# A change to a kernel

A Trainium2 kernel in raw Bass. Each change is traced through the code before it is run; then its result is given, and at the end why.

## The inputs

The reference program's inputs, by name, type and shape:

~~~text
x: float32 [1, 256, 1024]
ctx_4096: float32 [1, 4096, 1024]
L0_xattn_Wq: float32 [1536, 1024]
L0_xattn_Wk: float32 [384, 1024]
L0_xattn_Wv: float32 [384, 1024]
L0_xattn_Wo: float32 [1024, 1536]
L0_attn_w_q: float32 [1024, 1024]
L0_attn_w_k: float32 [1024, 1024]
L0_attn_w_v: float32 [1024, 1024]
L0_attn_w_out: float32 [1024, 1024]
L0_ffn_route_w: float32 [8, 1024]
L0_ffn_A: float32 [8, 16, 1024]
L0_ffn_Bw: float32 [8, 1024, 16]
L1_xattn_Wq: float32 [1024, 1024]
L1_xattn_Wk: float32 [1024, 256]
L1_xattn_Wv: float32 [1024, 256]
L1_xattn_Wo: float32 [1024, 1024]
L1_attn_Wq: float32 [1024, 1024]
L1_attn_Wk: float32 [1024, 256]
L1_attn_Wv: float32 [1024, 256]
L1_attn_Wo: float32 [1024, 1024]
L1_attn_cos: float32 [1024, 32]
L1_attn_sin: float32 [1024, 32]
L1_ffn_rmsnorm_weight: float32 [1024]
L1_ffn_Wg: float32 [2752, 1024]
L1_ffn_Wu: float32 [2752, 1024]
L1_ffn_Wd: float32 [1024, 2752]
~~~

## The kernel

This version passes the check below. Parts that the changes do not touch are left out, as marked.

~~~python
from collections import namedtuple
from contextlib import ExitStack
import numpy as np
import concourse.bass as bass
from concourse import mybir
F32 = mybir.dt.float32
F32R = mybir.dt.float32r
BF16 = mybir.dt.bfloat16
ALU = mybir.AluOpType
ACT = mybir.ActivationFunctionType
AX_X = mybir.AxisListType.X
P = 128
BANK = 512
ROUND = 12582912.0
QMAX = 127.0
T, D, CTX = 256, 1024, 4096
TT, KT = T // P, D // P
FF = 2752
# ... lines 19 to 21 left out
G0 = H0 // KV0
ROWS0 = H0 * HD0 // P
KV1, HD1, G1 = 8, 32, 4
S0 = CTX + T
NS0 = S0 // P
VW = P
V1W = KV1 * HD1
E_, R = 8, 16
SHARED = """x_in const_in scales_set ident_b_set small variance deviation xn_set
    panel_in0 panel_in1 panel_in2 panel_read unit_high unit_split unit_read row_made x_added x_stats""".split()
LATENT = """stage_in0 stage_in1 stage_in2 stage_in3 stage_in4 stage_in5 stage_in6 turned x_high_set x_split xnT_set wq_high_set wq_split q_made fourth_set q_high_set q_split
    w_high_set w_split c_high_set c_split made k_high_set v_high_set bank_read
    k_sent0 k_sent1 k_sent2 v0_sent0 v0_sent1 v1_sent0 v1_sent1 ones_set tops_turned top_high_set tops_split
    tops_placed q_low_sent q_low_in xnT_sent""".split()
WHOLE = """wf_in0 wf_in1 wf_in2 topped inverted inverse_sent0 inverse_sent1 inverse_in wt_in0 wt_in1 wt_in2 wt_in3 scaled shifted
    rounded spilled0 spilled1 spilled2 spilled3""".split()
CROSS = """kv_in0 kv_in1 kv_in2 kv_in3 key_ones scored exped low_set weighed raw_set acc_read normed out_high out_split""".split()
CAUSAL = """tables_in ones_set turned xnT_high_set xnT_split mask_set rot_read rot_done v_taken
    q_turned placed_act placed_dve k_turned kT_act kT_dve scored topped exped probs_turned moved_act moved_dve
    weighed o_set o_high_set o_split""".split()
SECOND = """k_in0 k_in1 rep_in0 rep_in1 rep_in2 rep_in3 q_in0 q_in1 v_in0 v_in1 ones_set turned xnT_set q_made
    q_high_set q_low_set max_made max_read neg_set neg_turned t_high_set tops_in scored exped added weighed summed
    q_panel_in upper_set products_read sums_read inverted normed shifted o_high_set o_split""".split()
FFN = """gain_in scales_turned scales_copied scales_sent scales_in chunk_in0 chunk_in1 chunk_in2 down_in x_rounded
    ints_set turned intsT_set made gate_scaled gate_bent up_scaled mixed hid_rounded hid_set hid_turned
    hid_copied product_made product_scaled out_set out_sent""".split()
LORA = "rank_in turned xnT_act xnT_dve routed hidden_turned hiddenT_set lora_made lora_read".split()
class Flag:
    def __init__(self, semaphore):
        self.semaphore, self.total, self.base = semaphore, 0, 0
    def up(self, step=1):
        self.total += step
        return self.semaphore, step
    def at(self, n):
        return self.semaphore, self.base + n
    def now(self):
        return self.semaphore, self.total
def flags(kind, names, semaphores):
    return namedtuple(kind, names)(*[Flag(z) for z in semaphores[:len(names)]])
def follow(kind, names, earlier):
    own = flags(kind, names, [f.semaphore for f in earlier])
    for mine, before in zip(own, earlier):
        mine.total = mine.base = before.total
    return own
def panel_plan(a):
    plan = []
    def halved(name, rows, k, split):
        for half in range(2):
            for first in range(0, rows, 4):
                plan.append((a[name][half, :, first * BANK:(first + 4) * BANK], 4 * BANK, k, split))
    halved("wo0", ROWS0, P, True)
    for name in ("wq_a", "wk_a", "wv_a", "wo_a"):
        halved(name, KT, P, True)
# ... lines 75 to 85 left out
def build(nc, a, out):
# ... lines 87 to 102 left out
    with ExitStack() as ctx:
        def sb(stack, name, shape, dtype=F32, side="left"):
            return stack.enter_context(nc.sbuf_tensor(name, shape, dtype, side=side))
        def new(stage, names):
            return [ctx.enter_context(nc.semaphore(f"{stage}_{n}")) for n in names]
        psum = ctx.enter_context(nc.psum_tensor("psum", [P, 8, BANK], F32))
# ... lines 109 to 113 left out
        lora = flags("Lora", LORA, new("lora", LORA))
        ffn = flags("Ffn", FFN, new("ffn", FFN))
        x = sb(ctx, "x", [P, TT, D])
        ident = sb(ctx, "ident", [P, P])
        stats = sb(ctx, "stats", [P, TT, 2, 6])
# ... lines 119 to 124 left out
        def begin():
# ... lines 126 to 128 left out
            sp.dma_start(ident[:], a["ident"]).then_inc(*s.const_in.up(16))
            act.wait_ge(*s.const_in.at(16))
            act.activation(ident_b[:], ident[:], ACT.Copy).then_inc(*s.ident_b_set.up())
        def dve_moments():
            dve.wait_ge(*s.small.now())
            for t in range(TT):
                done = dve.bn_aggr(moments[:, t, :], stats[:, t].rearrange("p h s -> p (h s)"))
            done.then_inc(*s.small.up())
        def dve_variance(eps, factor=1.0):
            dve.wait_ge(*s.small.now())
            dve.tensor_scalar(tiny[:, 0, :], moments[:, :, 1], factor, eps, ALU.mult,
                              ALU.add).then_inc(*s.variance.up())
        def act_deviation(n):
            act.wait_ge(*s.variance.at(n))
            act.activation(tiny[:, 1, :], tiny[:, 0, :], ACT.Sqrt).then_inc(*s.deviation.up())
        def dve_inverse_root(n):
            v, sd, r, w = (tiny[:, i, :] for i in range(4))
            dve.wait_ge(*s.deviation.at(n))
            dve.reciprocal(r, sd).then_inc(*s.small.up())
            dve.wait_ge(*s.small.now())
            dve.tensor_tensor(w, v, r, ALU.mult).then_inc(*s.small.up())
            dve.wait_ge(*s.small.now())
            dve.tensor_tensor(w, w, r, ALU.mult).then_inc(*s.small.up())
            dve.wait_ge(*s.small.now())
            dve.tensor_scalar(w, w, -0.5, 1.5, ALU.mult, ALU.add).then_inc(*s.small.up())
            dve.wait_ge(*s.small.now())
# ... lines 155 to 164 stand in the diff
        def pe_turn(src, bank, i, flag):
            for j in range(2):
                for t in range(TT):
                    k, at = 2 * i + j, (j * TT + t) * P
                    done = pe.transpose(psum[:, bank, at:at + P], src(t, slice(k * P, k * P + P)), ident[:])
            done.then_inc(*flag.up())
        def pe_turn_normed(n, src, first_bank, flag):
            for t in range(TT):
                pe.wait_ge(*s.xn_set.at(TT * (n - 1) + t + 1))
                for i in range(KT // 2):
                    for j in range(2):
                        k, at = 2 * i + j, (j * TT + t) * P
                        done = pe.transpose(psum[:, first_bank + i, at:at + P], src(t, slice(k * P, k * P + P)), ident[:])
                    if t == TT - 1:
                        done.then_inc(*flag.up())
        def bank_pair(bank):
            return psum[:, bank, :].rearrange("p (j n) -> p j n", j=2)
        plan = panel_plan(a)
        panels_in = (s.panel_in0, s.panel_in1, s.panel_in2)
        panel_stack, panel = ExitStack(), []
        unit_tiles = {}
        def unit_panel(u):
            return u // 2 if u < WO1 else PANEL_WO1 + (u - WO1) // 2
        def panel_unit(p):
# ... lines 189 to 202 left out
        def sp_panel(p):
            source, width, k, _ = plan[p]
            if p == WQ1 + 3:
                sp.dma_start(q_panel[0:k, 0:width], source).then_inc(*second.q_panel_in.up(16))
                return
            if p >= 3:
                if plan[p - 3][3]:
                    sp.wait_ge(*s.unit_split.at(panel_unit(p - 3) + 2))
                elif p - 3 < WQ1:
                    sp.wait_ge(*s.panel_read.at(p - 3 - ROUTE + 1))
                else:
                    sp.wait_ge(*second.q_made.at(4 if p - 3 < WQ1 + 2 else 8))
            sp.dma_start(panel[p % 3][0:k, 0:width], source).then_inc(*panels_in[p % 3].up(16))
# ... lines 216 to 219 left out
        def act_split(u):
# ... lines 221 to 224 left out
            act.activation(unit_pair(u)[0], unit_source(u), ACT.Copy).then_inc(*s.unit_high.up())
# ... lines 226 to 229 left out
        def pe_unit(u, k, stationary, banks, last, by_rows=False):
            high_w, low_w = unit_pair(u)
            pe.wait_ge(*s.unit_split.at(u + 1))
            for r, t in [(r, t) for t in range(TT) for r in range(2)] if by_rows else [(r, t) for r in range(2) for t in range(TT)]:
                at = slice(r * BANK, (r + 1) * BANK)
                high, low, ready = stationary[k + r]
                if ready and t == 0:
                    pe.wait_ge(*ready)
# ... lines 238 to 264 left out
        def dve_add_to_x(n, t, bank):
            block = x[:, t, n * BANK:(n + 1) * BANK]
            dve.tensor_tensor(block, psum[:, bank, :], block, ALU.add).then_inc(*s.x_added.up())
            dve.wait_ge(*s.x_added.now())
            dve.bn_stats(stats[:, t, n, :], block).then_inc(*s.small.up())
        def act_output(u0, per, ahead, upto):
            for u in range(2 * per):
                if u == per - 1:
                    act.activation(tiny[:, 7, 0:1], ident[:, 0:1], ACT.Sqrt)
                if u0 + u + ahead < upto:
                    act_split(u0 + u + ahead)
        def dve_output(nth, u0, per, ahead, upto, banks):
            for u in range(2 * per):
                if u % per == per - 1:
                    for t in range(TT):
# ... lines 280 to 283 left out
                        dve_add_to_x(u // per, t, banks[TT * (u // per) + t])
                if u0 + u + ahead < upto and u < 2 * per - 1:
                    dve_split(u0 + u + ahead)
        def dve_invert_row(rows, result, turned, few, read_flag, done_flag=s.small):
            n = rows.shape[-1]
            dve.transpose(turned, rows).then_inc(*read_flag.up())
            dve.wait_ge(*read_flag.now())
            dve.reciprocal(few, turned.rearrange("p (b j) -> p b j", j=32)[:, :, 0]).then_inc(*s.small.up())
# ... lines 292 to 296 left out
        class Whole:
            def __init__(self, q, blocks, rows, turned, inverses):
                self.q, self.blocks, self.rows, self.turned, self.inverses = q, blocks, rows, turned, inverses
# ... lines 300 to 314 left out
            def tile(self, r):
                n = r % len(self.turned)
                return self.turned[n], self.wt_in[n], self.spilled[n], r // len(self.turned)
            def turned_place(self, grid, z, i, m):
                return grid[:, 2 * m:2 * m + 2, i * BANK:i * BANK + self.width_of(z, i)]
            def dve_find_top(self, m):
# ... lines 321 to 323 left out
                n, slot = z * FT + tile, m % len(self.rows)
                top = w_parts[:, tile // 4, tile % 4, part:part + 1] if z == 2 else w_top[0:height, n:n + 1]
                dve.wait_ge(*self.wf_in[slot].at(16 * (m // len(self.rows) + 1)))
                dve.tensor_reduce(top, self.rows[slot][0:height, 0:cols], AX_X, ALU.max,
# ... lines 328 to 339 left out
            def pool_multiply(self, r):
                block, z, i, m = self.pairs[r]
                width = self.width_of(z, i)
                tile, wt_in, _, times = self.tile(r)
                both = tile[:, 0:2 * width].rearrange("p (z n) -> p z n", z=2)
# ... lines 345 to 347 left out
                pool.tensor_tensor(both, both,
                                   self.inverses[block % 2][:, 0:width].unsqueeze(1).broadcast_to([P, 2, width]),
                                   ALU.mult).then_inc(*self.q.scaled.up())
            def act_shift(self, r):
# ... lines 352 to 354 left out
                act.activation(tile[:, 0:2 * z], tile[:, 0:2 * z], ACT.Copy, bias=ROUND).then_inc(*self.q.shifted.up())
            def act_round(self, r):
# ... lines 357 to 359 left out
                act.activation(tile.bitcast(BF16)[:, 0:2 * z], tile[:, 0:2 * z], ACT.Copy,
# ... lines 361 to 367 left out
            def sp_load_rows(self, m):
# ... lines 369 to 371 left out
                slot, count = m % len(self.rows), len(self.rows)
                if m >= count:
                    sp.wait_ge(*self.q.topped.at(m - count + 1))
                sp.dma_start(self.rows[slot][0:height, 0:cols],
                             a[f"ffn_w{z}"][tile * P:tile * P + height, first:first + cols]).then_inc(
                                 *self.wf_in[slot].up(16))
            def sp_load_turned(self, r):
                _, z, i, m = self.pairs[r]
                tile, wt_in, spilled, times = self.tile(r)
                width = self.width_of(z, i)
                if times:
                    sp.wait_ge(*spilled.at(16 * times))
                sp.dma_start(tile[:, 0:2 * width].rearrange("p (z n) -> p z n", z=2),
                             self.turned_place(a[f"ffn_t{z}"].rearrange("(k p) n -> p k n", p=P), z, i, m)).then_inc(
                                 *wt_in.up(16))
            def sp_spill(self, r):
                _, z, i, m = self.pairs[r]
                tile, _, spilled, _ = self.tile(r)
                width = self.width_of(z, i)
                destination = (self.turned_place(qd_dram, z, i, m) if z == 2
                               else q_dram[z, i, :, 2 * m:2 * m + 2, 0:width])
                sp.wait_ge(*self.q.rounded.at(r + 1))
                sp.dma_start(destination, tile.bitcast(BF16)[:, 0:2 * width].rearrange(
# ... lines 395 to 400 left out
            def sp_load_inverses(self, block):
                n0, _ = self.row_columns(*self.blocks[block])
                width = self.width_of(*self.blocks[block])
# ... lines 404 to 406 left out
                sp.dma_start(self.inverses[block % 2][:, 0:width],
                             inverse_dram.rearrange("n p -> (n p)")[n0 * P:n0 * P + width].partition_broadcast(P)
# ... lines 409 to 418 left out
        def latent_stage():
# ... lines 420 to 422 left out
            rows = [sb(phase, f"wf_rows{i}", [P, D]) for i in range(3)]
            turned = [sb(phase, "wf_turned", [P, 2 * BANK])]
            xnT = sb(phase, "xnT_ab", [P, KT, T])
# ... lines 426 to 428 left out
            with ExitStack() as early:
# ... lines 430 to 433 left out
                with ExitStack() as first:
                    xn = sb(first, "xn_ab", [P, TT, D])
# ... lines 436 to 447 left out
            flat = xnT.rearrange("p k n -> p (k n)")
            turned += [staged[2][:, 0:2 * BANK], flat[:, 0:2 * BANK], flat[:, 2 * BANK:4 * BANK]]
# ... lines 450 to 472 left out
            whole = Whole(whole_b, [(0, 0), (1, 0), (2, 0), (0, 1), (1, 1), (2, 1)], rows, turned, inverses)
# ... lines 474 to 510 left out
            def tensor_program():
                pe.wait_ge(*s.const_in.at(16))
                pe_turn_normed(1, lambda t, ks: xn[:, t, ks], 0, b.turned)
# ... lines 514 to 531 left out
                for n in range(NCH):
# ... lines 533 to 535 left out
                    for what, i, j, k in chunk_steps(n):
# ... lines 537 to 565 left out
                        elif what == "vmm":
# ... lines 567 to 574 left out
                            for tokens, weights in ((high, w_high), (high, w_low), (low, w_high)):
                                for o, cols in outs[0:1] if latents else outs:
                                    last = pe.matmul(o, tokens[:, k, ts], weights[:, k, cols],
                                                     start=k == 0 and tokens is high and weights is w_high,
                                                     stop=k == KT - 1 and tokens is low)
# ... lines 580 to 585 left out
                pe.transpose(psum[0:32, 0, 0:P], neg_top0[:], ident[:]).then_inc(*b.tops_turned.up())
            def act_chunk(n, half):
# ... lines 588 to 592 left out
                tile, ready = arrived("c", 2 * n + half)
                act.wait_ge(*ready)
                src = tile[:, 0:4 * CH].rearrange("p (k n) -> p k n", k=4)
                act.activation(high, src, ACT.Copy).then_inc(*b.c_high_set.up())
# ... lines 597 to 610 left out
            def act_split_query(r):
                w, ready = arrived("q", r)
                act.wait_ge(*ready)
                if r >= 3:
                    act.wait_ge(*b.q_made.at(r - 2))
                act.activation(wq[r % 3][0][:], w[:, 0:KT * P], ACT.Copy).then_inc(*b.wq_high_set.up())
            def scalar_program():
                act_deviation(1)
                act_split_query(0)
                for i in range(KT // 2):
                    act.wait_ge(*b.turned.at(i + 1))
                    act.activation(x_high[:, 2 * i:2 * i + 2, :], bank_pair(i), ACT.Copy).then_inc(*b.x_high_set.up())
                act_split_query(1)
                act_split_query(2)
                for r in range(ROWS0):
# ... lines 626 to 628 left out
                    for what, k in beside[r]:
# ... lines 630 to 632 left out
                        w, ready = arrived("w", k)
                        act.wait_ge(*ready)
                        act.activation(w_high[:, k, :], w[:], ACT.Copy).then_inc(*b.w_high_set.up())
# ... lines 636 to 638 left out
                    act.activation(q_high[0:HD0, h * T:(h + 1) * T], src[0:HD0, :], ACT.Copy)
                    if i == 0 and kv >= 2:
                        act.wait_ge(*b.q_split.at(3 * kv - 3))
                    act.activation(fourth[kv % 2][32 * i:32 * i + 32, :], src[HD0:P, :],
                                   ACT.Copy).then_inc(*b.q_high_set.up())
                    if i == 2:
                        act.wait_ge(*b.q_high_set.at(r + 1))
                        act.activation(q_high[0:HD0, last * T:(last + 1) * T], fourth[kv % 2][:],
                                       ACT.Copy).then_inc(*b.fourth_set.up())
                turn, made = 0, 0
                for n in range(NCH):
# ... lines 650 to 652 left out
                    for what, i, j, k in chunk_steps(n):
# ... lines 654 to 662 left out
                        elif what == "k":
# ... lines 664 to 670 left out
                            act.activation(k_out[i][0][0:m, 0:tiles, :], src, ACT.Copy).then_inc(*b.k_high_set.up())
# ... lines 672 to 677 left out
                        elif what == "v":
# ... lines 679 to 684 left out
                            act.activation(v0_out[i][0][:, :, 0:HD0],
                                           psum[:, both[0], 0:KV0 * HD0].rearrange("p (h d) -> p h d", h=KV0),
                                           ACT.Copy).then_inc(*b.v_high_set.up())
                act.wait_ge(*b.tops_turned.at(1))
                act.activation(top_high[:], psum[0:32, 0, 0:P], ACT.Copy).then_inc(*b.top_high_set.up())
            def vector_program():
# ... lines 691 to 693 left out
                for t in range(TT):
                    for h in range(2):
                        dve.bn_stats(stats[:, t, h, :], x[:, t, h * BANK:(h + 1) * BANK]).then_inc(*s.small.up())
                dve_layernorm(1, [xn[:, t, :] for t in range(TT)])
# ... lines 698 to 701 left out
                for i in range(KT // 2):
                    dve.tensor_copy(xnT[:, 2 * i:2 * i + 2, :], bank_pair(i)).then_inc(*b.xnT_set.up())
# ... lines 704 to 796 left out
            def sync_program(some):
                nonlocal loaded, read
                def load(n):
                    what, i = order[n]
                    if earlier[n] is not None:
                        before, e = earlier[n]
                        if before == "q":
                            sp.wait_ge(*b.wq_split.at(e + 1))
                        elif before == "w":
# ... lines 806 to 914 left out
        def cross_stage():
# ... lines 916 to 980 left out
            def scalar_program():
# ... lines 982 to 990 left out
                def outputs_high(kv):
                    act.wait_ge(*c.normed.at(kv + 1))
                    act.activation(q_high[:, kv * G0 * T:kv * G0 * T + WIDE], raw[:, 0:WIDE],
                                   ACT.Copy).then_inc(*c.out_high.up())
                def take_raw(n):
                    kv = n // NS0
                    for half in range(2):
# ... lines 998 to 1001 left out
                        act.activation(raw[0:HD0, cols], psum[0:HD0, 4 + half, :], ACT.Copy).then_inc(*c.raw_set.up())
# ... lines 1003 to 1148 left out
        def causal_stage(name, f, norm, heads, kv_heads, hd, scale, interleaved, cos_dram, sin_dram, units, ahead, upto,
# ... lines 1150 to 1154 left out
            xn = sb(phase, f"xn_{name}", [P, TT, D])
# ... lines 1156 to 1174 left out
            before = s.x_added.total
# ... lines 1176 to 1182 left out
            def tensor_program():
# ... lines 1184 to 1186 left out
                def scores(h):
# ... lines 1188 to 1203 left out
                    for z, rows, bank in both:
                        pe.matmul(psum[:, bank, 0:P], qT[rows, z // per, 0:P], kT[rows, block, 0:P], start=False, stop=True,
                                  skip_group_check=True)
                    for z, rows, bank in both:
                        pe.matmul(psum[:, bank, P:3 * P], qT[rows, z // per, P:T], kT[rows, block, :], start=False,
                                  stop=True, skip_group_check=True).then_inc(*f.scored.up())
                def turn_probs(h):
# ... lines 1211 to 1213 left out
                    for i in range(3):
                        done = pe.transpose(psum[:, 4 + h % 2, i * P:(i + 1) * P],
                                            probs[h % 4][:, i * P:(i + 1) * P], ident[:])
# ... lines 1217 to 1239 left out
                pe_turn_normed(norm, lambda t, ks: xn[:, t, ks], 4, f.turned)
# ... lines 1241 to 1291 left out
            def scalar_program():
                def placed(i):
                    act.wait_ge(*f.q_turned.at(i + 1))
                    act.activation(qT[:, 2 * i:2 * i + 2, :], bank_pair(i), ACT.Copy).then_inc(*f.placed_act.up())
                def split(u):
                    if u < upto:
                        act_split(u)
                act_deviation(norm)
                for i in range(KT // 2):
                    act.wait_ge(*f.turned.at(i + 1))
                    act.activation(xnT_high[:, 2 * i:2 * i + 2, :], bank_pair(4 + i),
                                   ACT.Copy).then_inc(*f.xnT_high_set.up())
                if ahead == 3:
                    split(u_q + 2)
                act.wait_ge(*f.tables_in.at(48))
                act.activation(mask_b[:], mask, ACT.Copy).then_inc(*f.mask_set.up())
                for u in range(8):
                    split(u_q + u + ahead)
                if wide:
                    for u in range(8):
                        split(u_k + u + ahead)
# ... lines 1313 to 1316 left out
                    for u in range(8):
                        split(units[2] + u + ahead)
                        if u % 4 == 3:
                            act.wait_ge(*s.unit_read.at(units[2] + u + 1))
                            for t in range(TT):
                                act.activation(v[:, t, u // 4 * BANK:(u // 4 + 1) * BANK],
                                               psum[:, u // 4 * 2 + t, :], ACT.Copy).then_inc(*f.v_taken.up())
                else:
                    for u in range(4):
                        split(u_k + u + ahead)
# ... lines 1327 to 1329 left out
                    for t in range(TT):
                        act.activation(v[:, t, :], psum[:, 6 + t, 0:KW], ACT.Copy).then_inc(*f.v_taken.up())
                    placed(2)
                for i in range(0, KW // P // 2, 2):
                    act.wait_ge(*f.k_turned.at(i + 1))
                    act.activation(kT[:, 2 * i:2 * i + 2, :], bank_pair(4 + i), ACT.Copy).then_inc(*f.kT_act.up())
                beside()
                for h in range(0, heads + 6, 2):
                    if 0 <= h - 4 < heads:
# ... lines 1339 to 1342 left out
                        act.activation(probsT[m % 8][:], psum[:, 4, 0:3 * P], ACT.Copy).then_inc(*f.moved_act.up())
# ... lines 1344 to 1353 left out
                    if h >= 6 and (h - 4) % per == 0:
                        n = (h - 4) // per - 1
                        act.wait_ge(*f.o_set.at(n + 1))
                        act.activation(oT_high[:, n, :], o[:, n % 2, :], ACT.Copy).then_inc(*f.o_high_set.up())
                act_output(u_o, KT // 2, ahead, upto)
            def vector_program():
# ... lines 1360 to 1387 left out
                def split(u):
                    if u < upto:
                        dve_split(u)
# ... lines 1391 to 1400 left out
                dve_layernorm(norm, [xn[:, t, :] for t in range(TT)])
# ... lines 1402 to 1407 left out
                if ahead == 3:
                    split(u_q + 2)
                for u in range(8):
                    split(u_q + u + ahead)
# ... lines 1412 to 1414 left out
                if wide:
                    for u in range(8):
                        split(u_k + u + ahead)
# ... lines 1418 to 1424 left out
                    for u in range(8):
                        split(units[2] + u + ahead)
                else:
                    for u in range(4):
                        split(u_k + u + ahead)
# ... lines 1430 to 1468 left out
            def sync_program():
                sp.wait_ge(*s.x_added.at(before))
# ... lines 1471 to 1484 left out
        REP = 1024
# ... lines 1486 to 1497 left out
        def sp_load_keys(kv):
            rows, k = slice(kv * HD1, (kv + 1) * HD1), k_rows[kv % 2]
            if kv >= 2:
                sp.wait_ge(*second.scored.at(2 * NS1 * (kv - 1)))
            for first, source in ((0, k1_high), (HD1, k1_high), (2 * HD1, k1_low)):
                sp.dma_start(k[first:first + HD1, :].bitcast(F32), source[rows, :]).then_inc(*k_in[kv % 2].up(16))
        HALVED = 16 + 2
        def halves_of(quads):
            return quads + min(quads, HALVED)
        def sp_load_four(kv, piece):
            rows, at = slice(kv * HD1, (kv + 1) * HD1), slice(piece * REP, (piece + 1) * REP)
            if kv:
                sp.wait_ge(*second.max_made.at(halves_of(16 * (kv - 1) + 4 * (piece + 1))))
            for g in range(G1):
                sp.dma_start(k_four[piece][g * HD1:(g + 1) * HD1, :].bitcast(F32),
                             k1_high[rows, at]).then_inc(*rep_in[piece].up(16))
        def sp_load_values(pair):
            if pair >= 2:
                sp.wait_ge(*second.weighed.at(NS1 // 2 * 2 * (pair - 1)))
            sp.dma_start(v_pair[pair % 2][:],
                         v1_dram[:, :, pair * 2 * HD1:(pair + 1) * 2 * HD1]).then_inc(*v_in[pair % 2].up(16))
        def lora_stage():
            phase = ExitStack()
            xn = probs[:, 0:2, :]
            xnT = probs[:, 2:4, :].rearrange("p a (k n) -> p (a k) n", n=T)
            rank = sb(phase, "rank", [P, E_])
            chosen = sb(phase, "chosen", [P, TT, 2, E_])
            best = sb(phase, "best", [P, TT, 2])
            hidden = sb(phase, "hidden_e", [P, TT, E_ * R])
            hiddenT = sb(phase, "hiddenT_e", [P, T])
            width = E_ + E_ * R
# ... lines 1529 to 1553 stand in the diff
                            done.then_inc(*lora.lora_made.up())
            def scalar_program():
                act_deviation(3)
                for i in range(0, KT // 2, 2):
# ... lines 1558 to 1565 stand in the diff
                    dve.wait_ge(*lora.turned.at(i + 1))
                    dve.tensor_copy(xnT[:, 2 * i:2 * i + 2, :], bank_pair(4 + i)).then_inc(*lora.xnT_dve.up())
# ... lines 1568 to 1574 stand in the diff
                    dve.wait_ge(*s.small.now())
                    dve.scalar_tensor_tensor(out=ranks, in0=product[:, 0:E_], scalar=top, in1=rank[:],
                                             op0=ALU.is_equal, op1=ALU.mult).then_inc(*s.small.up())
                    dve.wait_ge(*s.small.now())
                    dve.tensor_reduce(first, ranks, AX_X, ALU.max).then_inc(*s.small.up())
                    dve.wait_ge(*s.small.now())
                    dve.tensor_scalar(weights, ranks, first, top, ALU.is_equal, ALU.mult).then_inc(*s.small.up())
                    dve.wait_ge(*s.small.now())
                    dve.tensor_tensor(hidden[:, t, :].rearrange("p (e r) -> p e r", r=R),
# ... lines 1584 to 1593 stand in the diff
                for piece in range(CTX // REP):
                    sp_load_four(0, piece)
                sp_load_keys(0)
                sp_load_values(0)
                sp_panel(WQ1 + 3)
                sp_panel(WQ1 + 1)
                sp_panel(WQ1 + 2)
            sync_program()
            vector_program()
            scalar_program()
            tensor_program()
            phase.close()
        lora_stage()
        def second_stage():
            f = second
            phase = attn1
            q_nat_high = sb(phase, "q_nat_high", [P, KV1, T], F32R)
            q_nat_low = sb(phase, "q_nat_low", [P, KV1, T], F32R)
            q_rows = [sb(phase, f"q_rows{i}", [3 * HD1 + 1, G1 * T], F32R) for i in range(2)]
            added = [sb(phase, f"added{i}", [P, G1 * T]) for i in range(4)]
            ones = sb(phase, "ones_f", [P, HD1])
            odd = sb(phase, "odd_f", [2 * HD1, G1 * T])
            inverse = sb(phase, "inverse_f", [2 * HD1, BANK])
# ... lines 1617 to 1626 left out
            xn_parts = [probs[:, t, :] for t in range(TT)]
            xnT_parts = [probs[:, 2 + i, :] for i in range(2)]
            before = s.x_added.total
# ... lines 1630 to 1641 left out
            def tensor_program():
                quads = 0
                def maxima():
# ... lines 1645 to 1655 left out
                    for g in range(G1):
# ... lines 1657 to 1660 left out
                        rows = slice(g * HD1, (g + 1) * HD1)
                        done = pe.matmul(psum[:, MAXIMA + g, :], q_nat_high[rows, kv, t * P:(t + 1) * P],
                                         k_four[piece][rows, at:at + BANK], start=True, stop=True)
                    done.then_inc(*f.max_made.up())
                    quads += 1
                def turn_tops(kv):
                    pe.wait_ge(*f.neg_set.at(kv + 1))
                    pe.transpose(psum[0:G1 * TT, MAXIMA, 0:P], neg_top1[:], ident[:]).then_inc(*f.neg_turned.up())
# ... lines 1669 to 1721 left out
                pe_turn_normed(4, lambda t, ks: xn_parts[t][:, ks], 4, f.turned)
# ... lines 1723 to 1772 left out
            def scalar_program():
                def tops(kv):
# ... lines 1775 to 1777 left out
                    act.activation(t_high[:], psum[0:G1 * TT, MAXIMA, 0:P], ACT.Copy).then_inc(*f.t_high_set.up())
                def soften(n, between=None):
                    if n >= 6:
                        act.wait_ge(*f.weighed.at(n // 2 - 2))
                        act.wait_ge(*f.added.at(n // 2 - 2))
                    for half in range(2):
                        if half and between is not None:
                            tops(between)
                        act.wait_ge(*f.scored.at(2 * n + half + 1))
                        act.activation(probs[:, n % 6, half * BANK:(half + 1) * BANK], psum[:, half, :], ACT.Exp,
                                       scale=scale).then_inc(*f.exped.up())
                def upper(kv, bank):
                    at = (bank - PRODUCTS) * BANK
                    if bank == PRODUCTS:
                        act.wait_ge(*f.weighed.at(PER * (kv + 1)))
                        if kv:
                            act.wait_ge(*f.normed.at(kv))
                    else:
                        act.wait_ge(*f.summed.at(PER * (kv + 1)))
                    act.activation(odd[:, at:at + BANK], psum[64:128, bank, :], ACT.Copy).then_inc(*f.upper_set.up())
                def move_output(kv, g):
                    if g == 0:
                        act.wait_ge(*f.normed.at(kv + 1))
                        if kv:
                            act.wait_ge(*f.o_split.at(kv))
                    act.activation(o_raw[g * HD1:(g + 1) * HD1, :],
                                   inverse[g // 2 * HD1:(g // 2 + 1) * HD1, g % 2 * T:(g % 2 + 1) * T],
                                   ACT.Copy).then_inc(*f.shifted.up())
                def outputs_high(kv):
                    act.wait_ge(*f.shifted.at(4 * kv + 4))
                    act.activation(oT_high[:, kv, :], o_raw[:], ACT.Copy).then_inc(*f.o_high_set.up())
                act_deviation(4)
                for i in range(KT // 2):
                    act.wait_ge(*f.turned.at(i + 1))
                    act.activation(xnT_parts[i // 2][:, i % 2 * 2 * T:(i % 2 + 1) * 2 * T], psum[:, 4 + i, :],
                                   ACT.Copy).then_inc(*f.xnT_set.up())
                for kv in range(KV1):
                    act.wait_ge(*f.q_made.at(kv + 1))
                    act.activation(q_nat_high[:, kv, :], psum[:, kv % 4, 0:T], ACT.Copy).then_inc(*f.q_high_set.up())
                tops(0)
                soften(0)
                soften(1)
                unit = WO1
                for pair in range(PAIRS):
                    kv, p = divmod(pair, PER)
                    if kv and p == 2:
                        upper(kv - 1, SUMS)
                    if pair + 1 < PAIRS:
                        soften(2 * pair + 2)
                    if p == PER - 1:
                        upper(kv, PRODUCTS)
                    if pair + 1 < PAIRS:
                        soften(2 * pair + 3, kv + 1 if p == 12 and kv + 1 < KV1 else None)
                    if kv and 7 <= p < 7 + G1:
                        move_output(kv - 1, p - 7)
                    elif kv and p == 7 + G1:
                        outputs_high(kv - 1)
                    if pair >= ahead_from and unit < WO1 + 2:
# ... lines 1836 to 1844 left out
            def vector_program():
                quads = 0
                def maxima():
                    nonlocal quads
                    kv, chunk, t = quad_of(quads)
                    quads += 1
                    parts = ((0, 2), (2, 4)) if quads <= HALVED else ((0, 4),)
                    for first, end in parts:
                        dve.wait_ge(*f.max_made.at(halves_of(quads) - (end < G1)))
                        dve.tensor_reduce(top1[:, first:end, t, chunk], psum[:, MAXIMA + first:MAXIMA + end, :], AX_X,
                                          ALU.max).then_inc(*f.max_read.up())
                    if quads % QUADS == 0:
                        dve.wait_ge(*f.max_read.now())
                        if kv:
                            dve.wait_ge(*f.neg_turned.at(kv))
                        dve.tensor_reduce(neg_top1[:], top1[:].rearrange("p g t c -> p (g t) c"), AX_X, ALU.max,
                                          negate=True).then_inc(*f.neg_set.up())
                def total(kv, bank, flag):
                    at = slice((bank - PRODUCTS) * BANK, (bank - PRODUCTS + 1) * BANK)
                    dve.wait_ge(*f.upper_set.at(2 * kv + bank - PRODUCTS + 1))
                    dve.tensor_tensor(odd[:, at], psum[0:64, bank, :], odd[:, at], ALU.add).then_inc(*flag.up())
                def invert(kv, half):
                    rows = slice(half * HD1, (half + 1) * HD1)
                    dve.wait_ge(*f.sums_read.at(kv + 1))
                    if kv:
# ... lines 1870 to 1876 stand in the diff
                    dve.wait_ge(*f.q_high_set.at(kv + 1))
                    dve.tensor_tensor(q_nat_low[:, kv, :], psum[:, kv % 4, 0:T], q_nat_high[:, kv, :].bitcast(F32),
                                      ALU.subtract).then_inc(*f.q_low_set.up())
                while quads < QUADS + 2:
                    maxima()
                unit = WO1
                for pair in range(PAIRS):
                    kv, p = divmod(pair, PER)
                    if p == PER - 1:
                        total(kv, PRODUCTS, f.products_read)
                    if kv and p == 2:
                        total(kv - 1, SUMS, f.sums_read)
                    while quads < quads_by(pair, 1):
                        maxima()
                    if kv and p in (3, 5):
                        invert(kv - 1, p // 2 - 1)
                    if pair >= ahead_from and unit < WO1 + 2:
                        dve_split(unit)
                        unit += 1
                total(KV1 - 1, SUMS, f.sums_read)
                invert(KV1 - 1, 0)
                invert(KV1 - 1, 1)
                dve_output(3, WO1, KT // 2, 2, WQ_B + 2, (0, 1, 4, 5))
# ... lines 1900 to 1926 left out
            def sync_program():
                def load_queries(kv):
# ... lines 1929 to 1932 left out
                    for g in range(G1):
                        rows, at = slice(g * HD1, (g + 1) * HD1), slice(g * T, (g + 1) * T)
                        for first, source in ((0, q_nat_high), (HD1, q_nat_low), (2 * HD1, q_nat_high)):
                            sp.dma_start(q[first:first + HD1, at].bitcast(F32),
                                         source[rows, kv, :].bitcast(F32)).then_inc(*q_in[kv % 2].up(16))
# ... lines 1938 to 1981 left out
        def pe_turn_scales():
            pe.transpose(psum[0:NQ, 7, 0:P], w_scale[:], ident[:]).then_inc(*ffn.scales_turned.up())
        def act_copy_scales():
            act.wait_ge(*ffn.scales_turned.at(1))
            act.activation(ws_turned[:], psum[0:NQ, 7, 0:P], ACT.Copy).then_inc(*ffn.scales_copied.up())
        def sp_chunk(i):
            width = min(BANK, FF - i * BANK)
            for which in range(2):
                tile = gate_up[i % 3][:, which, 0:KT * width].rearrange("p (k n) -> p k n", n=width)
                sp.dma_start(tile, q_dram[which, i, :, :, 0:width]).then_inc(*chunk_in[i % 3].up(16))
# ... lines 1992 to 2007 left out
        def whole_number_stage():
            phase = ExitStack()
            xn = sb(phase, "xn_h", [P, TT, D])
# ... lines 2011 to 2023 left out
            before = s.x_added.total
# ... lines 2025 to 2031 left out
            def tensor_program():
                def turn_rows(t):
# ... lines 2034 to 2037 left out
                    done.then_inc(*ffn.turned.up())
                def gate_and_up(n):
                    i, t, width, gate_bank, up_bank = shape_of(n)
# ... lines 2041 to 2047 left out
                    for which, bank in ((0, gate_bank), (1, up_bank)):
                        for k in range(KT):
                            done = pe.matmul(psum[:, bank, 0:width], intsT[:, k, t * P:(t + 1) * P],
                                             gate_up[i % 3][:, which, k * width:(k + 1) * width], start=k == 0,
                                             stop=k == KT - 1)
                        done.then_inc(*ffn.made.up())
                def turn_hidden(t):
                    for first in pieces:
                        bank = psum[:, first // 8 + 4 * t, :].bitcast(BF16).rearrange("p (k n) -> p k n", n=P)
                        pe.wait_ge(*ffn.hid_set.at(len(pieces) * t + first // 8 + 1))
                        for k in range(first, min(first + 8, FT)):
                            rows = min(P, FF - k * P)
                            done = pe.transpose(bank[0:rows, k - first, :], hid_i[t][:, k * P:k * P + rows], ident_b[:])
                        done.then_inc(*ffn.hid_turned.up())
                def project(t):
                    for n in range(2):
# ... lines 2064 to 2070 left out
                        for k in range(FT):
                            if n == 0 and k % 8 == 0:
                                pe.wait_ge(*ffn.hid_copied.at(len(pieces) * t + k // 8 + 1))
                            rows = min(P, FF - k * P)
                            done = pe.matmul(psum[:, bank, :], hid_T[t][0:rows, k * P:(k + 1) * P],
                                             down[0:rows, k, n * BANK:(n + 1) * BANK], start=k == 0,
# ... lines 2077 to 2087 left out
            def scalar_program():
# ... lines 2089 to 2092 left out
                def settle_hidden(t):
                    for first in pieces:
                        at = slice(first * P, min(FF, (first + 8) * P))
                        act.wait_ge(*ffn.hid_rounded.at(len(pieces) * t + first // 8 + 1))
                        act.activation(hid_i[t][:, at], hid[:, t, at], ACT.Copy, bias=-ROUND).then_inc(*ffn.hid_set.up())
                act_deviation(6)
                for t in range(TT):
                    act.wait_ge(*ffn.x_rounded.at(t + 1))
                    act.activation(ints[:, t, :], xn[:, t, :], ACT.Copy, bias=-ROUND).then_inc(*ffn.ints_set.up())
                    act.wait_ge(*ffn.turned.at(t + 1))
                    act.activation(intsT[:, :, t * P:(t + 1) * P],
                                   psum[:, 1 + 6 * t, :].bitcast(BF16).rearrange("p (k n) -> p k n", n=P),
                                   ACT.Copy).then_inc(*ffn.intsT_set.up())
# ... lines 2106 to 2110 left out
            def vector_program():
                def mix(n):
                    i, t, width, gate_bank, up_bank = shape_of(n)
                    at = slice(i * BANK, i * BANK + width)
                    gate, up, sc = g_part[n % 2][:, 0:width], u_part[n % 2][:, 0:width], x_scale[:, t:t + 1]
# ... lines 2116 to 2118 left out
                    dve.scalar_tensor_tensor(out=gate, in0=psum[:, gate_bank, 0:width], scalar=sc, in1=ws_g[:, at],
                                             op0=ALU.mult, op1=ALU.mult).then_inc(*ffn.gate_scaled.up())
                    dve.wait_ge(*ffn.made.at(2 * n + 2))
                    dve.scalar_tensor_tensor(out=up, in0=psum[:, up_bank, 0:width], scalar=sc, in1=ws_u[:, at],
# ... lines 2123 to 2154 left out
                def finish_rows(t):
                    for n in range(2):
                        at = slice(n * BANK, (n + 1) * BANK)
                        dve.wait_ge(*ffn.product_made.at(2 * t + n + 1))
                        dve.scalar_tensor_tensor(out=xn[:, t, at], in0=psum[:, 3 + 4 * n, :],
# ... lines 2160 to 2162 left out
                        dve.tensor_tensor(x[:, t, at], xn[:, t, at], x[:, t, at], ALU.add).then_inc(*ffn.out_set.up())
# ... lines 2164 to 2166 left out
                for t in range(TT):
                    most, sc, factor, inv = (z[:, t:t + 1] for z in (largest, x_scale, x_factor, x_inverse))
                    dve.scalar_tensor_tensor(out=xn[:, t, :], in0=x[:, t, :], scalar=moments[:, t, 0:1], in1=gain[:],
                                             op0=ALU.subtract, op1=ALU.mult).then_inc(*s.small.up())
                    dve.wait_ge(*s.small.now())
                    dve.tensor_reduce(most, xn[:, t, :], AX_X, ALU.max,
# ... lines 2173 to 2184 left out
                    dve.tensor_scalar(xn[:, t, :], xn[:, t, :], factor, ROUND, ALU.mult,
# ... lines 2186 to 2195 left out
            def sync_program():
                sp.wait_ge(*s.x_added.at(before))
# ... lines 2198 to 2217 left out
def layouts(i):
    c = np.ascontiguousarray
    P_, KT = 128, 8
    def tiled(w, width):
        k, n = w.shape
        return c(w.reshape(k // P_, P_, n // width, width).transpose(2, 1, 0, 3).reshape(n // width, P_, -1))
    def in_sets(w):
        return w.reshape(2, 4, 4, 32, 1024).transpose(0, 2, 1, 3, 4).reshape(1024, 1024)
    a = {"x": i["x"], "ident": np.eye(P_, dtype=np.float32)}
# ... lines 2227 to 2272 left out
~~~

## The check

Each version is built for the chip and then run in the instruction-level simulator with its race detector on. The run must end, and the outputs must be finite and agree with the reference within bounds. A version can fail by a data race, a semaphore race, a deadlock, NaN or inf, wrong values, a read of memory that it has not written, or a refusal by the build. The simulator fills memory that was never written with NaN and refuses most reads of bytes that still belong to an earlier tile.

## Change 1, to the kernel above

~~~diff
--- before.py
+++ after.py
@@ -155,10 +155,12 @@
             dve.tensor_tensor(r, r, w, ALU.mult).then_inc(*s.small.up())
             dve.wait_ge(*s.small.now())
             return r
-        def dve_layernorm(n, xn):
+        def dve_layernorm(n, xn, rows=None):
             dve_moments()
             dve_variance(1e-5)
             r = dve_inverse_root(n)
+            if rows is not None:
+                dve.wait_ge(*s.x_added.at(rows))
             for t in range(TT):
                 dve.tensor_scalar(xn[t], x[:, t, :], moments[:, t, 0:1], r[:, t:t + 1],
                                   ALU.subtract, ALU.mult).then_inc(*s.xn_set.up())
@@ -1529,25 +1531,30 @@
             route_w, lora_w = panel[ROUTE % 3], panel[LORA_B % 3]
             before = s.x_added.total
             def tensor_program():
+                for t, n in ((0, 0), (0, 1), (1, 0), (1, 1)):
+                    pe.wait_ge(*s.x_added.at(before - 3 + 2 * n + t if n == 0 else before - 1 + t))
+                    if (t, n) == (1, 0):
+                        pe.wait_ge(*s.x_added.at(before - 1))
+                    pe.matmul(psum[:, 2 * t + n, :], ident[:], x[:, t, n * BANK:(n + 1) * BANK], start=True, stop=False)
                 pe_turn_normed(3, lambda t, ks: xn[:, t, ks], 4, lora.turned)
                 pe.wait_ge(*lora.xnT_act.at(2))
                 pe.wait_ge(*lora.xnT_dve.at(2))
                 pe.wait_ge(*panels_in[ROUTE % 3].at(16 * (ROUTE // 3 + 1)))
                 for k in range(KT):
                     for t in range(TT):
-                        done = pe.matmul(psum[:, t, 0:width], xnT[:, k, t * P:t * P + P],
+                        done = pe.matmul(psum[:, 4 + t, 0:width], xnT[:, k, t * P:t * P + P],
                                          route_w[:, k * width:(k + 1) * width], start=k == 0, stop=k == KT - 1)
                 done.then_inc(*s.panel_read.up())
                 pe.wait_ge(*lora.routed.at(TT))
                 for t in range(TT):
-                    done = pe.transpose(psum[:, 2, t * P:(t + 1) * P], hidden[:, t, :], ident[:])
+                    done = pe.transpose(psum[:, 6, t * P:(t + 1) * P], hidden[:, t, :], ident[:])
                 done.then_inc(*lora.hidden_turned.up())
                 pe.wait_ge(*lora.hiddenT_set.at(1))
                 pe.wait_ge(*panels_in[LORA_B % 3].at(16 * (LORA_B // 3 + 1)))
-                for n in range(2):
-                    for t in range(TT):
-                        done = pe.matmul(psum[:, 4 + 2 * n + t, :], hiddenT[:, t * P:(t + 1) * P],
-                                         lora_w[:, n * BANK:(n + 1) * BANK], start=True, stop=True)
+                for t in range(TT):
+                    for n in range(2):
+                        done = pe.matmul(psum[:, 2 * t + n, :], hiddenT[:, t * P:(t + 1) * P],
+                                         lora_w[:, n * BANK:(n + 1) * BANK], start=False, stop=True)
                         if n == 1 and t == 1:
                             done.then_inc(*s.panel_read.up())
                         else:
@@ -1558,8 +1565,12 @@
                     act.wait_ge(*lora.turned.at(i + 1))
                     act.activation(xnT[:, 2 * i:2 * i + 2, :], bank_pair(4 + i), ACT.Copy).then_inc(*lora.xnT_act.up())
                 act.wait_ge(*lora.hidden_turned.at(1))
-                act.activation(hiddenT[:], psum[:, 2, 0:T], ACT.Copy).then_inc(*lora.hiddenT_set.up())
+                act.activation(hiddenT[:], psum[:, 6, 0:T], ACT.Copy).then_inc(*lora.hiddenT_set.up())
                 act.activation(tiny[:, 7, 0:1], ident[:, 0:1], ACT.Sqrt)
+                for t in range(TT):
+                    act.wait_ge(*(s.panel_read.at(2) if t else lora.lora_made.at(2)))
+                    act.activation(x[:, t, :], psum[:, 2 * t:2 * t + 2, :].rearrange("p a n -> p (a n)"),
+                                   ACT.Copy).then_inc(*s.x_added.up())
             def vector_program():
                 dve_layernorm(3, [xn[:, t, :] for t in range(TT)])
                 for i in range(1, KT // 2, 2):
@@ -1568,7 +1579,7 @@
                 for t in range(TT):
                     top, first = best[:, t, 0:1], best[:, t, 1:2]
                     ranks, weights = chosen[:, t, 0, :], chosen[:, t, 1, :]
-                    product = psum[:, t, 0:width]
+                    product = psum[:, 4 + t, 0:width]
                     dve.wait_ge(*s.panel_read.at(1))
                     dve.wait_ge(*lora.rank_in.at(16))
                     dve.tensor_reduce(top, product[:, 0:E_], AX_X, ALU.max).then_inc(*s.small.up())
@@ -1584,10 +1595,10 @@
                                       product[:, E_:width].rearrange("p (e r) -> p e r", r=R),
                                       weights.unsqueeze(2).broadcast_to([P, E_, R]),
                                       ALU.mult).then_inc(*lora.routed.up())
-                for n in range(2):
-                    for t in range(TT):
-                        dve.wait_ge(*(s.panel_read.at(2) if n == 1 and t == 1 else lora.lora_made.at(2 * n + t + 1)))
-                        dve_add_to_x(n, t, 4 + 2 * n + t)
+                for t in range(TT):
+                    for n in range(2):
+                        dve.wait_ge(*(s.panel_read.at(2) if n == 1 and t == 1 else lora.lora_made.at(2 * t + n + 1)))
+                        dve.bn_stats(stats[:, t, n, :], psum[:, 2 * t + n, :]).then_inc(*s.small.up())
             def sync_program():
                 sp.wait_ge(*s.x_added.at(before))
                 sp.dma_start(rank[:], a["rank"]).then_inc(*lora.rank_in.up(16))
@@ -1870,7 +1881,7 @@
                         dve.wait_ge(*f.shifted.at(4 * kv))
                     dve.wait_ge(*s.small.now())
                     dve_invert_row(odd[rows, BANK:2 * BANK], inverse[rows, :], sums[:], few[:], s.small, f.inverted)
-                dve_layernorm(4, xn_parts)
+                dve_layernorm(4, xn_parts, before)
                 for kv in range(KV1):
                     for _ in range(2 if kv else 0):
                         maxima()
~~~

### Trace

1. The hunks in order.
 - `dve_layernorm` gains `rows=None`, and with it a wait on `s.x_added` before x is read.
 - Lora tensor program: four new matmuls `ident` by `x` into banks 0 to 3, `start=True, stop=False`. Route matmuls move from banks 0, 1 to 4, 5. The hidden transpose moves from bank 2 to 6. The final products go to banks 2t+n with `start=False`, with loops now t outer, n inner.
 - Lora scalar program: `hiddenT` is read from bank 6. Two new copies move banks 2t, 2t+1 into `x[:, t, :]` and raise `x_added`.
 - Lora vector program: `product` is read from bank 4+t. `dve_add_to_x` is replaced by `bn_stats` straight from PSUM.
 - Second stage: layernorm 4 passes `before`.

2. The new waits on `x_added`. The earlier output calls `dve_add_to_x(u // per, t, ...)`, so the last four increments are (n,t) = (0,0), (0,1), (1,0), (1,1), at before-3, before-2, before-1 and before. The new loop runs (t,n).
 - (0,0) waits before-3, which covers x[:,0,0:512].
 - (0,1) waits before-1, which covers n=1, t=0.
 - (1,0) waits before-2, and also before-1.
 - (1,1) waits before.
 Each half of x is written before its matmul. DVE waits `x_added.now()` after each add, so these increments come one by one and no other increment meets the waits early.

3. Do the new matmuls overwrite banks that the preceding stage still reads? Its `banks` tuple for `dve_output` stands in omitted lines. The printed waits fit (0,1,2,3): bank 0 is free at before-3, bank 1 at before-2 (waited to before-1), bank 2 at before-1, bank 3 at before. The add that raises the flag is itself the PSUM reader. With the tuple omitted, nothing printed shows a clash.

4. Operands. `ident` and `x` are both F32 in SBUF, 128 partitions, 512 moving columns, one bank of output. `ident` was loaded under `const_in`, which PE awaited in the first stage. ident.T @ x gives x, in fp32.

5. Does the open group survive until the product? Between them PE writes banks 4 to 7 only: transposes 4..7, route 4 and 5, hidden 6. The Trainium skill's PSUM page says that `first_mm` clears bits over the bank containing its output, so banks 0 to 3 keep their bits. The late product with `start=False` covers the same 128 x 512 region and adds. The region matches exactly, with start on the first matmul and stop on the second, so the group is well formed. The sum is x plus the lora output, as before.

6. Reuse of 4, 5 and 6. `pe_turn_normed` fills 4..7. ACT reads i=0 and 2 (banks 4, 6); DVE reads 1 and 3 (5, 7). PE waits `xnT_act.at(2)` and `xnT_dve.at(2)` before the route matmuls. So 4 and 5 are read out, and 6 too, before the rewrite. DVE reads 4+t after `panel_read.at(1)`; the hidden transpose to bank 6 waits `routed.at(TT)`. ACT reads bank 6 after `hidden_turned`. These are ordered.

7. Final counts. PE issues (0,0), (0,1), (1,0) raising `lora_made` to 1, 2, 3, then (1,1) raising `panel_read` to 2. DVE waits 2t+n+1 = 1, 2, 3, then `panel_read.at(2)`. ACT waits `lora_made.at(2)` for t=0, so banks 0 and 1 are complete, and `panel_read.at(2)` for t=1. All match.

8. Does ACT overwrite x while someone reads it? The PE identity reads precede the lora products in PE order, and matmuls complete in program order. DVE's layernorm 3 reads raise `xn_set`, which PE awaited long before `lora_made`. DVE now takes its statistics from PSUM and reads no x here. No reader is left open.

9. Both engines read the same PSUM banks. ACT reads banks 0 and 1 after `lora_made.at(2)`; DVE's `bn_stats` on bank 1 starts from the same value, with nothing between them. For t=1 both may read bank 3 after `panel_read.at(2)`. The PSUM page says that two engines on one bank and quadrant collide, reads against reads included. On a chip this is a genuine exposure. As a data race it is two reads of unchanged bytes, so no value depends on their order in memory; whether the check counts reads against reads is not settled by the printed lines. PE writes to 2 and 3 during the t=0 reads touch other banks. This suspicion stays open.

10. `x_added` now has an ACT producer. ACT's increments follow `lora_made`, which follows PE's waits up to before, hence all DVE increments. SP's wait at before precedes `rank_in`, which DVE awaits before `routed`, so it too is met before ACT's increments. Total becomes before+2. The second stage takes `before = s.x_added.total` after the lora programs are built, since ACT's `up()` runs in `scalar_program`. Later DVE increments follow its own wait in layernorm 4, so producers do not mix.

11. Layernorm 4. `dve_moments` waits `s.small.now()`, which includes the four new `bn_stats`. The inverse root needs `act_deviation(4)`, after ACT's two copies; those need only PE's products, so there is no cycle. The wait `x_added.at(before)` then precedes the reads of x, closing the ACT-to-DVE dependency that the removed same-engine add used to cover. The `bn_stats` operand is one fp32 PSUM tensor of 512 elements, with output in SBUF, which is legal.

12. Banks 0 to 3 in the second stage. PE's first writes there follow `pe_turn_normed(4, ...)`, which needs `xn_set` from layernorm 4, after DVE's `bn_stats` and after both ACT copies. The second stage therefore cannot overwrite them early. ACT's operand spans two adjacent banks contiguously, 1024 elements, within the 4K PSUM limit.

13. Weighing. Values, counts, banks and dependencies close. The riskiest newly written access is ACT's store to x, closed by `dve.wait_ge(*s.x_added.at(rows))`. What remains is the ACT and DVE read-read overlap on banks 1 and 3; if the check treats it as a bank conflict, the failure is a data race. With both sides only reading, a pass is the likelier forecast, with reduced confidence.

Verdict before the run: it passes the check (chance of passing: 60 in 100).

### Result

The version failed with a data race.

~~~text
PsumBankConflict: PSUM bank conflict (core 0): Activation READ(psum) and the earlier DVE READ(psum) both use PSUM bank 0, partitions 0-31, and nothing orders them: the earlier instruction is DVE instruction #985 and engine Activation is only synchronized with DVE instructions through #984.
Prior Instruction I-13031 : DVE BNStats wait:S[lora_lora_made]>=1 out=[dt.float32@stats_set:[[24, 128], [1, 6]]] in=[dt.float32@psum_set:[[4096, 128], [1, 512]]]  update:S[shared_small]++1
Current Instruction I-13048 : ACT Activation wait:S[lora_lora_made]>=2 out=[dt.float32@x_set:[[2048, 128], [1, 1024]]] in=[dt.float32@psum_set:[[4096, 128], [1, 1024]], 0, 1, 0] func=ActivationFunctionType.Copy  update:S[shared_x_added]++1
~~~

## Trying a fix

Step 9 found this overlap. I-13031 is `bn_stats` for (0, 0), waiting `lora_made` 1; I-13048 is ACT's t=0 copy, waiting 2. PE raises both counts, so neither orders DVE #985 before ACT on bank 0. ACT needs DVE's completion; `s.small` already counts it.

~~~diff
--- before.py
+++ after.py
@@ -1570,4 +1570,5 @@
                 for t in range(TT):
                     act.wait_ge(*(s.panel_read.at(2) if t else lora.lora_made.at(2)))
+                    act.wait_ge(*s.small.at(s.small.total - 2 * (TT - 1 - t)))
                     act.activation(x[:, t, :], psum[:, 2 * t:2 * t + 2, :].rearrange("p a n -> p (a n)"),
                                    ACT.Copy).then_inc(*s.x_added.up())
~~~

`vector_program` is built before `scalar_program`, and its last four `s.small` increments are the four `bn_stats`. The waits at total-2 and total therefore cover banks 0, 1 and then 2, 3. Later increments follow in DVE order, and those `bn_stats` need only PE, so no cycle forms. The remaining risk is a later fault, in the second stage, that the stopped run hid, or an increment of `s.small` in a left-out line. Chance of passing: 87 in 100.

The patched version passed the check.

The patch cures the fault: ACT now copies a row's banks only after DVE's statistics of that row, on flags already there. It gives up the overlap of each copy with those reads. The forecast's "those `bn_stats` need only PE" is too narrow: PE's products wait `hiddenT_set`, which ACT raises, but before its copies, so there is still no cycle. The patched version was not run on a chip.

## Why change 1 failed

The deciding rule is the Trainium skill's PSUM page: no two engines may be on one bank and quadrant at once, reads against reads included. A chip would be exposed: the page measured `PSUM_COLLISION` with status 1004, and colliding readers mostly got wrong data. Before change 1, ACT did not read these products; only DVE's `dve_add_to_x` did.

The trace in hindsight. Step 9 went wrong. It reached the overlap and cited the page, then wrote "As a data race it is two reads of unchanged bytes, so no value depends on their order in memory". That was assumed: the same page says that colliding readers mostly get wrong data. The step left the suspicion open, and step 13 counted it towards a pass.

Step 9 also named only banks 1 and 3. Bank 0, the reported one, is exposed too: DVE starts at `lora_made.at(1)`, and nothing makes that read end before ACT starts at `lora_made.at(2)`. Bank 2 stands the same way for t=1. Setting ACT's wait beside DVE's shows that neither names a flag raised by the other engine's read. The patched version's wait on `s.small` does.

The waits recounted in steps 2, 7 and 10 hold. Step 3 admits that the `banks` tuple is omitted.

To carry over. When a change gives a second engine a read of a PSUM bank and quadrant that another engine also reads, look for a wait by one, direct or through other engines, on a flag raised by the other's read or by a later instruction of that engine that shows the read complete. A shared wait on PE's product orders neither reader against the other, and reads collide as well.
